# A change to a kernel

A Trainium2 kernel in raw Bass. Each change is traced through the code before it is run; then its result is given, and at the end why.

## The inputs

From the reference program:

~~~python
kernel_name = 'mk_perceiver_d2_seqx_r2_d7f2dc'
~~~

The reference program's inputs, by name, type and shape:

~~~text
x: float32 [1, 512, 512]
ctx_1024: float32 [1, 8192, 512]
mask_S2_ik0: int32 [8192]
L0_xattn_qkv_w: float32 [1536, 512]
L0_xattn_proj_w: float32 [512, 512]
L0_xattn_proj_b: float32 [512]
L0_attn_sin: float32 [2048, 32]
L0_attn_cos: float32 [2048, 32]
L0_attn_decay: float32 [16, 2, 1]
L0_attn_Wq: float32 [512, 512]
L0_attn_Wv: float32 [512, 512]
L0_attn_Wo: float32 [512, 512]
L0_attn_Wg: float32 [512, 512]
L0_attn_ln_g: float32 [512]
L0_attn_ln_b: float32 [512]
L0_ffn_w_gate: float32 [1536, 512]
L0_ffn_w_up: float32 [1536, 512]
L0_ffn_w_down: float32 [512, 1536]
L1_xattn_Wq: float32 [512, 512]
L1_xattn_Wkv: float32 [64, 512]
L1_xattn_Wc: float32 [512, 512]
L1_attn_W_in: float32 [2320, 512]
L1_attn_conv_w: float32 [1280, 4]
L1_attn_conv_b: float32 [1280]
L1_attn_dt_bias: float32 [16]
L1_attn_A_log: float32 [16]
L1_attn_D: float32 [16]
L1_attn_norm_w: float32 [1024]
L1_attn_W_out: float32 [512, 1024]
L1_ffn_w1: float32 [2048, 512]
L1_ffn_conv_w: float32 [2048, 1, 3]
L1_ffn_conv_b: float32 [2048]
L1_ffn_w2: float32 [512, 2048]
~~~

## The kernel

This version passes the check below. Parts that the changes do not touch are left out, as marked.

~~~python
from contextlib import ExitStack
import concourse.bass as bass
from concourse import mybir
F32 = mybir.dt.float32
F16 = mybir.dt.float16
BF16 = mybir.dt.bfloat16
I32 = mybir.dt.int32
U32 = mybir.dt.uint32
ALU = mybir.AluOpType
ACT = mybir.ActivationFunctionType
AX = mybir.AxisListType
RMAX = bass.bass_isa.ReduceOp.max
RADD = bass.bass_isa.ReduceOp.add
P = 128
D = 512
DT = D // P
N = 512
NT = N // P
# ... lines 19 to 24 left out
ROUND = 12582912.0
FF0 = 1536
F0T = FF0 // P
# ... lines 28 to 80 left out
def perceiver_kernel(nc, a, out, stages=6):
    ctx = ExitStack()
    with ctx:
# ... lines 84 to 87 left out
        X = sb("X", [P, NT, D], F32)
        XN = sb("XN", [P, NT, D], F32)
        XT = sb("XT", [P, DT, N], F32)
        IDENT = sb("IDENT", [P, P], F32)
# ... lines 92 to 102 left out
        EPSC = sb("EPSC", [P, 1], F32)
        STATS = sb("STATS", [P, NT, 6], F32)
        MV = sb("MV", [P, NT, 2], F32)
        STD = sb("STD", [P, NT], F32)
        RSTD = sb("RSTD", [P, NT], F32)
        COLS = sb("COLS", [P, 64], F32)
        SM = sb("SM", [P, 64], F32)
        arena = sb("arena", [P, 178 * 256], F32)
        PS = ctx.enter_context(nc.psum_tensor("PS", [P, 8, 512], F32))
        def view(at, shape, dt=F32):
# ... lines 113 to 141 left out
        x_done = sem("x_done")
        out_psum = sem("out_psum")
        ln_stats = sem("ln_stats")
        ln_var = sem("ln_var")
        ln_std = sem("ln_std")
        ln_rstd = sem("ln_rstd")
        ln_xn = sem("ln_xn")
        xt_psum = sem("xt_psum")
        xt_ready = sem("xt_ready")
        dve_order = sem("dve_order")
        settled = sem("settled")
        act_order = sem("act_order")
# ... lines 154 to 187 stand in the diff
                act.copy(XT[:, c, :], PS[:, c, :]).then_inc(xt_ready, 1)
        class Order:
            def __init__(self, eng, s):
                self.eng, self.s, self.n = eng, s, 0
            def add(self, n):
                self.n += n
# ... lines 194 to 200 left out
            def wait(self):
                self.eng.wait_ge(self.s, self.n)
# ... lines 203 to 211 left out
        RUNMAX = view(168 * K, [N])
        COLMAX = view(170 * K, [N])
# ... lines 214 to 221 stand in the diff
        s0_wqk_psum = sem("s0_wqk_psum")
        s0_wqk = sem("s0_wqk")
# ... lines 224 to 245 left out
        s0_z = sem("s0_z")
# ... lines 247 to 252 left out
        def s0_sp(sp):
# ... lines 254 to 262 left out
            sp.dma_start(WVT[:, :, :], a["wvT0"].rearrange("(t p) c -> p t c", p=P)).then_inc(w_in[0], 16)
            sp.dma_start(PROJT[:, :, :], a["projT0"].rearrange("(t p) c -> p t c", p=P)).then_inc(w_in[0], 16)
# ... lines 265 to 296 left out
        def s0_pool(pool, link):
            with pool.Fori(0, PAIRS) as i:
                for b in range(2):
# ... lines 300 to 303 left out
                    pool.tensor_scalar(CHI[:, b], CR[:, b], 1.0, 0.0, ALU.mult, ALU.add).then_inc(s0_hi, 1)
                    pool.wait_ge(s0_hi, c + 1 + AHEAD_SPLIT)
                    pool.tensor_tensor(CLO[:, b], CR[:, b], CHI[:, b], ALU.subtract).then_inc(s0_lo, 1)
# ... lines 307 to 310 left out
            with pool.Fori(0, PAIRS) as i:
                for b in range(2):
                    c = i * 2 + b
                    for j in range(CH):
                        pool.tensor_tensor(ST[:, c * CH + j, :], ST[:, c * CH + j, :], COLMAX,
                                           ALU.subtract).then_inc(s0_shift, 1)
# ... lines 317 to 319 left out
                            pool.wait_ge(s0_pv, c * CH + 1)
                            settle(pool)
# ... lines 322 to 328 stand in the diff
            transpose_x_act(act, 0)
# ... lines 330 to 338 left out
            with act.Fori(0, PAIRS) as i:
                for b in range(2):
                    c = i * 2 + b
                    for j in range(CH):
# ... lines 343 to 347 left out
                        settle(act)
# ... lines 349 to 359 stand in the diff
                dve.wait_ge(s0_q_hi, c + 1)
                dve.scalar_tensor_tensor(out=QLO[:, c, :], in0=PS[:, c, :], scalar=Q_SCALE, in1=QHI[:, c, :],
                                         op0=ALU.mult, op1=ALU.subtract).then_inc(s0_q_lo, 1)
# ... lines 363 to 372 left out
            with dve.Fori(0, PAIRS) as i:
                for b in range(2):
# ... lines 375 to 379 left out
                    for j in range(CH):
                        k = c * CH + j
                        dve.wait_ge(s0_c_hi, k + 1 + AHEAD_TILES)
                        dve.scalar_tensor_tensor(out=CLO[:, b, j, :], in0=CR[:, b, j, :],
                                                 scalar=MASKC[:, b, j:j + 1], in1=CHI[:, b, j, :],
                                                 op0=ALU.mult, op1=ALU.subtract).then_inc(s0_c_lo, 1)
                        dve.wait_ge(s0_p_hi, k + 1)
                        dve.wait_ge(s0_pv, k + 2)
                        dve.tensor_tensor(PLO[:, j, :], ST[:, k, :], PHI[:, j, :],
                                          ALU.subtract).then_inc(s0_p_lo, 1)
                        dve.wait_ge(s0_sum, k + 1)
                        dve.tensor_tensor(PSUMS, PSUMS, ST[:, k, :], ALU.add).then_inc(s0_sum, 1)
            dve.wait_ge(pe_marks, PE_MARK["s0_den"])
            link(dve.reciprocal(COLS[:, 0:NT], PS[:, 4, 0:NT]))
            for t in range(NT):
                dve.tensor_scalar(O[:, t, :], PS[:, t, :], COLS[:, t:t + 1], None, ALU.mult).then_inc(s0_o, 1)
            for p in range(4):
                requantise(dve, link, p)
            dve.wait_ge(bias_in, 16)
# ... lines 399 to 406 stand in the diff
                for d in range(DT):
# ... lines 408 to 414 stand in the diff
                for c in range(DT):
                    ins = pe.matmul(PS[:, e, :], WQK[:, c, e * P:(e + 1) * P], XT[:, c, :],
# ... lines 417 to 460 left out
            pe.wait_ge(w_in[0], 64)
# ... lines 462 to 476 stand in the diff
        Y = view(58 * K, [DT, N])
# ... lines 478 to 489 left out
        def s1_loads(sp):
            for n, name in enumerate(("WvT", "WqT", "WgT", "WoT")):
                sp.dma_start(RW[:, n], a[name].rearrange("(t p) c -> p t c", p=P)).then_inc(w_in[1], 16)
# ... lines 493 to 498 left out
        def s1_act(act, link):
# ... lines 500 to 506 stand in the diff
                    act.wait_ge(raw_in[r % 2], 16 * (r // 2 + 1))
# ... lines 508 to 517 left out
            for e in range(DT):
                act.wait_ge(s1_cent, e + 1)
# ... lines 520 to 527 stand in the diff
                dve.wait_ge(s1_proj, 3 * e + 1)
                dve.tensor_tensor_scan(STATE[:, e, :], LAM[:, e:e + 1].to_broadcast([P, N]), PS[:, (3 * e) % 8, :],
                                       0.0, ALU.mult, ALU.add).then_inc(s1_state, 1)
                dve.wait_ge(s1_state, e + 1)
                dve.wait_ge(s1_proj, 3 * e + 2)
                dve.tensor_tensor(Y[:, e, :], PS[:, (3 * e + 1) % 8, :], STATE[:, e, :],
# ... lines 534 to 537 left out
            for e in range(DT):
                dve.tensor_tensor(Y[:, e, :], Y[:, e, :], PS[:, 4, :], ALU.subtract).then_inc(s1_cent, 1)
            dve.wait_ge(act_marks, ACT_MARK["s1_std"])
            dve.reciprocal(RSTDB, RSTDB).then_inc(dve_marks, 1)
            dve.wait_ge(dve_marks, DVE_MARK["s1_rstd"])
            dve.wait_ge(s1_gate, DT)
            for e in range(DT):
                link(dve.scalar_tensor_tensor(out=Y[:, e, :], in0=Y[:, e, :], scalar=LNG[:, e:e + 1], in1=RSTDB,
                                              op0=ALU.mult, op1=ALU.mult))
                dve.scalar_tensor_tensor(out=Y[:, e, :], in0=Y[:, e, :], scalar=LNB[:, e:e + 1], in1=GATE[:, e, :],
                                         op0=ALU.add, op1=ALU.mult).then_inc(s1_mod, 1)
            requantise(dve, link, 9)
            dve.wait_ge(pool_marks, POOL_MARK["s1_wall"])
            link(dve.tensor_reduce(W_MEAN[:, :], COLS[:, 56:64].rearrange("p (w n) -> p w n", w=2), AX.X, ALU.add))
            link(dve.tensor_scalar(W_MEAN[:, :], W_MEAN[:, :], 1.0 / (FF1 * D), 1e-5, ALU.mult, ALU.max))
# ... lines 553 to 563 stand in the diff
                    g = 3 * e + n
# ... lines 565 to 570 stand in the diff
            pe.wait_ge(s1_y, DT)
            pe.wait_ge(s1_gate, DT)
            for e in range(DT):
                ins = pe.matmul(PS[:, 4, :], MEANW[:, :], Y[:, e, :], start=(e == 0), stop=(e == DT - 1))
# ... lines 575 to 578 left out
            ins.then_inc(pe_marks, 1)
# ... lines 580 to 586 stand in the diff
        GT = view(24 * K, [F0T, N])
        SG = view(48 * K, [F0T, N])
        PIECE = FF0
        PIECES = 3 * F0T * D // PIECE
# ... lines 591 to 594 left out
        FW = view(106 * K, [3, F0T * D])
# ... lines 596 to 598 left out
        DNW = FW[:, 2].rearrange("p (t o) -> p t o", t=F0T)
        TILE_MAG = view(105 * K, [2, F0T])
        SLICES = 3
        PER = F0T // SLICES
        AM = COLS[:, 8:13]
# ... lines 604 to 612 left out
        s2_mag = sem("s2_mag")
        s2_tmag = sem("s2_tmag")
# ... lines 615 to 632 left out
        def requantise(dve, link, p):
            if p < PIECES:
# ... lines 635 to 638 left out
                dve.reciprocal(BRC[:, p, :], BSC[:, p, :]).then_inc(s2_brc, 1)
            if p >= 2:
# ... lines 641 to 643 left out
                link(dve.scalar_tensor_tensor(out=w, in0=w, scalar=ROUND,
                                              in1=BSC[:, p, :].unsqueeze(2).to_broadcast([P, NBLK, QB]),
                                              op0=ALU.subtract, op1=ALU.mult))
# ... lines 647 to 653 left out
        def add_round(act, p):
            act.wait_ge(s2_scaled, p + 1)
            act.activation(FRAW[:, p % 4, :], FRAW[:, p % 4, :], ACT.Copy, bias=ROUND).then_inc(s2_rounded, 1)
        def tiles(v, k):
            return v[:, k * PER:(k + 1) * PER, :]
        def s2_pool(pool, link):
            for n in range(4):
                if n == 1:
                    scale_pieces(pool, 10, PIECES)
                pool.wait_ge(s2_mag, n + 1)
                pool.partition_all_reduce(AR[:, n:n + 1], AM[:, n:n + 1], P, RMAX).then_inc(s2_all, 1)
            pool.wait_ge(s2_scale, 4)
            for k in range(SLICES):
                link(pool.tensor_scalar(tiles(UP, k), tiles(UP, k), RC[:, 3:4], ROUND, ALU.mult, ALU.add))
                pool.tensor_scalar(tiles(UP, k), tiles(UP, k), -ROUND, SC[:, 3:4], ALU.add, ALU.mult).then_inc(s2_up_q, 1)
            pool.wait_ge(s2_mag, 5)
            pool.partition_all_reduce(AR[:, 4:5], AM[:, 4:5], P, RMAX).then_inc(s2_all, 1)
        def take_up(act, start, end):
            for g in range(start, end):
# ... lines 673 to 679 stand in the diff
                act.copy(GT[:, g, :], PS[:, g % 8, :]).then_inc(s2_gt, 1)
# ... lines 681 to 683 left out
            for k in range(SLICES):
                act.activation(tiles(GT, k), tiles(GT, k), ACT.Copy, scale=RC[:, 1:2], bias=ROUND).then_inc(s2_gt_r, 1)
            take_up(act, 0, 3)
            for k in range(SLICES):
                act.wait_ge(s2_gt_q, k + 1)
                act.activation(tiles(SG, k), tiles(GT, k), ACT.Sigmoid).then_inc(s2_sg, 1)
                take_up(act, 3 + k, 4 + k)
            for k in range(SLICES):
                act.wait_ge(s2_sg, k + 1)
                act.activation(tiles(SG, k), tiles(SG, k), ACT.Copy, scale=65536.0, bias=ROUND).then_inc(s2_sg_r, 1)
                take_up(act, 6 + k, 7 + k)
            take_up(act, 9, F0T)
            act.wait_ge(s2_scale, 3)
            for k in range(SLICES):
                act.activation(tiles(GT, k), tiles(GT, k), ACT.Copy, scale=RC[:, 2:3], bias=ROUND).then_inc(s2_p_r, 1)
# ... lines 699 to 704 stand in the diff
                if last is not None:
                    link(dve.tensor_scalar(AR[:, n:n + 1], AR[:, n:n + 1], SC[:, last:last + 1], None, ALU.mult))
                link(dve.tensor_scalar(SC[:, n:n + 1], AR[:, n:n + 1], 1.0 / 32767.0, 1e-12, ALU.mult, ALU.max))
                if last is None:
                    dve.reciprocal(RC[:, n:n + 1], SC[:, n:n + 1]).then_inc(s2_scale, 1)
                else:
                    link(dve.reciprocal(RC[:, n:n + 1], SC[:, n:n + 1]))
# ... lines 712 to 722 stand in the diff
                dve.tensor_scalar(XN[:, t, :], XN[:, t, :], ROUND, SC[:, 0:1], ALU.subtract, ALU.mult).then_inc(ln_xn, 1)
            def tile_magnitude(n, v, g, copied):
                dve.wait_ge(copied, g + 1)
                dve.tensor_reduce(TILE_MAG[:, n, g:g + 1], v[:, g, :], AX.X, ALU.max,
                                  apply_absolute_value=True).then_inc(s2_tmag, 1)
            for g in range(F0T):
# ... lines 729 to 735 stand in the diff
                dve.wait_ge(s2_gt_r, k + 1)
                dve.tensor_scalar(tiles(GT, k), tiles(GT, k), ROUND, SC[:, 1:2], ALU.subtract,
# ... lines 738 to 740 left out
            for k in range(SLICES):
                dve.wait_ge(s2_sg_r, k + 1)
                link(dve.tensor_scalar(tiles(SG, k), tiles(SG, k), ROUND, 65535.0, ALU.subtract, ALU.min))
                link(dve.scalar_tensor_tensor(out=tiles(GT, k), in0=tiles(SG, k), scalar=1.0 / 65536.0, in1=tiles(GT, k),
                                              op0=ALU.mult, op1=ALU.mult))
                dve.tensor_reduce(TILE_MAG[:, 0, k:k + 1], tiles(GT, k), AX.XY, ALU.max,
                                  apply_absolute_value=True).then_inc(s2_tmag, 1)
# ... lines 748 to 759 stand in the diff
                dve.wait_ge(s2_p_r, k + 1)
                dve.wait_ge(s2_up_q, k + 1)
                link(dve.scalar_tensor_tensor(out=tiles(GT, k), in0=tiles(GT, k), scalar=ROUND, in1=tiles(UP, k),
# ... lines 763 to 769 stand in the diff
                dve.wait_ge(s2_h_r, k + 1)
# ... lines 771 to 781 stand in the diff
                    at = n * F0T + g
                    if at >= 8:
                        if at - 8 < F0T:
                            pe.wait_ge(s2_gt, at - 7)
# ... lines 786 to 791 stand in the diff
            pe.wait_ge(s2_w, PIECES)
# ... lines 793 to 802 stand in the diff
        WV1 = view(96 * K, [DT, DH])
# ... lines 804 to 859 left out
        def s3_sp(sp):
# ... lines 861 to 866 left out
            sp.wait_ge(s2_up_psum, F0T)
            with sp.Fori(0, PAIRS) as i:
# ... lines 869 to 872 left out
                sp.wait_ge(x_done, NT * 3)
# ... lines 874 to 876 left out
        def s3_pool(pool, link):
# ... lines 878 to 883 left out
            pool.wait_ge(s2_up_psum, F0T)
            with pool.Fori(0, PAIRS) as i:
                for b in range(2):
# ... lines 887 to 890 left out
                    pool.tensor_scalar(CHI3[:, b], CR3[:, b], 1.0, 0.0, ALU.mult, ALU.add).then_inc(s3_hi, 1)
                    pool.wait_ge(s3_hi, c + 1 + AHEAD_SPLIT)
                    pool.tensor_tensor(CLO3[:, b], CR3[:, b], CHI3[:, b], ALU.subtract).then_inc(s3_lo, 1)
            pool.wait_ge(x_done, NT * 3)
# ... lines 895 to 900 left out
            for u in range(UNITS):
                pool.wait_ge(s3_rs, u + 1)
# ... lines 903 to 909 stand in the diff
                act.copy(QHI3[:, e, :], PS[:, 4 + e, :]).then_inc(s3_q_hi, 1)
                act.wait_ge(s3_q_lo, e + 1)
                act.activation(QS[:, e, :], PS[:, 4 + e, :], ACT.Copy, scale=float(DH) ** -0.5).then_inc(s3_qs, 1)
            for c in range(DT):
                act.wait_ge(s3_memt_psum, c + 1)
                act.copy(MEMT[:, c, :], PS[:, c, :]).then_inc(s3_memt, 1)
            def turn(u):
# ... lines 917 to 920 left out
                act.copy(PTB[:, h % 2, :, t * P:(t + 1) * P],
                         PS[:, 4 + u % 2, :].rearrange("p (m l) -> p m l", m=NT)).then_inc(s3_pt[1], 1)
            for u in range(UNITS + LAG):
                if u < UNITS:
# ... lines 925 to 927 left out
                    act.activation(PB[:, u % 6, :], PS[:, u % 4, :], ACT.Exp, bias=NMAX[:, u:u + 1],
# ... lines 929 to 931 left out
                if u >= LAG + 3 and (u - LAG - 3) % 16 == 15:
                    g = (u - LAG - 3) // 16
                    act.wait_ge(s3_pv, 4 * (g + 1))
# ... lines 935 to 942 stand in the diff
            with dve.Fori(0, PAIRS) as i:
# ... lines 944 to 959 left out
                dve.tensor_scalar(TMID, TMID, -1.0, ROUND, ALU.max, ALU.add).then_inc(s3_whole, 1)
                dve.wait_ge(s3_whole, i + 1)
                dve.tensor_scalar(W12B[:, i, :], TMID, ROUND, None, ALU.subtract).then_inc(s3_tern, 1)
            dve.wait_ge(pool_marks, POOL_MARK["s3_iota"])
            link(dve.tensor_copy(FROM_ENDF, FROM_END))
            link(dve.tensor_reduce(BEST, TOPV.rearrange("p c t -> p t c"), AX.X, ALU.max))
            link(dve.tensor_tensor(TOPI, FROM_ENDF, TOPI, ALU.subtract))
            link(dve.tensor_tensor(TOPV, TOPV, BEST.unsqueeze(1).to_broadcast([P, NCH, NT]), ALU.is_equal))
            link(dve.tensor_tensor(TOPI, TOPI, TOPV, ALU.mult))
            link(dve.tensor_reduce(BEST, TOPI.rearrange("p c t -> p t c"), AX.X, ALU.max))
            dve.tensor_scalar(MEMIDX, BEST, -1.0, float(M), ALU.mult, ALU.add).then_inc(dve_marks, 1)
# ... lines 971 to 980 left out
            for u in range(UNITS + LAG):
                if u < UNITS:
                    dve.wait_ge(s3_logits, u + 1)
                    dve.tensor_reduce(NMAX[:, u:u + 1], PS[:, u % 4, :], AX.X, ALU.max,
                                      negate=True).then_inc(s3_nmax, 1)
                if 1 <= u <= UNITS:
                    dve.wait_ge(s3_p, u)
                    dve.reciprocal(RS3[:, u - 1:u], RS3[:, u - 1:u]).then_inc(s3_rs, 1)
# ... lines 989 to 1002 stand in the diff
            pe.wait_ge(s3_q_lo, DT)
# ... lines 1004 to 1021 left out
            for c in range(DT):
                for t in range(NT):
                    ins = pe.transpose(PS[:, c, t * P:(t + 1) * P], MEM[:, t, c * P:(c + 1) * P], IDENT[:, :])
# ... lines 1025 to 1042 left out
            def turn(u):
# ... lines 1044 to 1046 left out
                for m in range(NT):
                    ins = pe.transpose(PS[:, 4 + u % 2, m * P:(m + 1) * P], PB[:, u % 6, m * P:(m + 1) * P],
                                       IDENT[:, :])
# ... lines 1050 to 1067 left out
            for t in range(NT):
                for c in range(DT):
# ... lines 1070 to 1075 stand in the diff
        CV = view(106 * K, [CVT, N])
        ZG = view(127 * K, [NT, SSM_I])
# ... lines 1078 to 1097 left out
        NLA = view(SMALL + 2816, [SSM_H])
# ... lines 1099 to 1129 left out
        def s4_sp(sp):
            sp.wait_ge(x_done, NT * 4)
# ... lines 1132 to 1134 left out
                sp.dma_start(dst, a[name].partition_broadcast(P)).then_inc(small_in, 16)
        def s4_pool(pool, link):
# ... lines 1137 to 1143 stand in the diff
            link(act.activation(DTE, DTE, ACT.Exp, scale=-1.0))
            act.wait_ge(small_in, 6 * 16)
            link(act.activation(ALOG, ALOG, ACT.Exp))
            act.activation(DTE, DTE, ACT.Ln, bias=1.0).then_inc(act_marks, 1)
            for g in range(CVT + 2):
                if g < CVT:
                    act.wait_ge(s4_conv_psum, g + 1)
                    act.copy(XBC[:, g, 3:], PS[:, g % 4, :]).then_inc(s4_conv_in, 1)
# ... lines 1152 to 1158 left out
            for q in range(NT):
# ... lines 1160 to 1163 left out
                for h in range(SSM_H):
                    act.wait_ge(s4_decay_psum, (SSM_H * q + h) // 4 + 1)
                    ins = act.activation(DECAY[:, h, :], PS[:, 4 + h // 4, (h % 4) * P:(h % 4 + 1) * P], ACT.Exp,
                                         bias=NLA[:, h:h + 1])
# ... lines 1168 to 1173 left out
            act.activation(RMS, MS, ACT.Sqrt, scale=1.0 / SSM_I, bias=EPSC[:, 0:1]).then_inc(act_marks, 1)
            for c in range(IT):
                act.wait_ge(s4_yt_psum, c + 1)
# ... lines 1177 to 1184 stand in the diff
                              DTB.unsqueeze(1).to_broadcast([P, NT, SSM_H]), ALU.add).then_inc(dve_marks, 1)
            dve.wait_ge(act_marks, ACT_MARK["s4_softplus"])
            link(dve.scalar_tensor_tensor(out=DTV, in0=DTV, scalar=0.0, in1=DTE, op0=ALU.max, op1=ALU.add))
# ... lines 1188 to 1190 left out
            for g in range(CVT):
                dve.wait_ge(s4_conv_in, g + 1)
                link(dve.tensor_scalar(CV[:, g, :], XBC[:, g, 0:N], CONVW[:, g, 0:1], CONVB[:, g:g + 1],
                                       ALU.mult, ALU.add))
                for k in range(1, 4):
                    ins = dve.scalar_tensor_tensor(out=CV[:, g, :], in0=XBC[:, g, k:k + N], scalar=CONVW[:, g, k:k + 1],
                                                   in1=CV[:, g, :], op0=ALU.mult, op1=ALU.add)
# ... lines 1198 to 1203 left out
            for q in range(NT):
# ... lines 1205 to 1210 left out
                dve.tensor_tensor(LA[:, 1, :], LA[:, 2, :], LA[:, 0, :], ALU.subtract).then_inc(s4_la, 1)
# ... lines 1212 to 1226 left out
                link(dve.tensor_tensor(YS[:, q, :], PS[:, 0:2, :].rearrange("p a b -> p (a b)"), YS[:, q, :], ALU.add))
                if q:
# ... lines 1229 to 1231 left out
                    link(dve.tensor_tensor(YS[:, q, :], YS[:, q, :], TMP, ALU.add))
# ... lines 1233 to 1238 left out
                dve.tensor_tensor(HS, HS, PS[:, 6:8, :].rearrange("p a b -> p (a b)"), ALU.add).then_inc(s4_hs, 1)
            dve.wait_ge(act_marks, ACT_MARK["s4_rms"])
            link(dve.reciprocal(RMS, RMS))
# ... lines 1242 to 1255 stand in the diff
            for g in range(CVT):
                if g >= 4:
                    pe.wait_ge(s4_conv_in, g - 3)
                for c in range(DT):
                    ins = pe.matmul(PS[:, g % 4, :], WIN[:, c, SSM_I + g * P:SSM_I + (g + 1) * P], XT[:, c, :],
                                    start=(c == 0), stop=(c == DT - 1))
                ins.then_inc(s4_conv_psum, 1)
            for g in range(2 * NT):
# ... lines 1264 to 1266 left out
                for c in range(DT):
                    ins = pe.matmul(PS[:, 4 + half, :], XT[:, c, t * P:(t + 1) * P],
# ... lines 1269 to 1273 left out
            for q in range(NT):
# ... lines 1275 to 1278 left out
                for c in range(IT):
                    pe.transpose(PS[:, c // 4, (c % 4) * P:(c % 4 + 1) * P], CV[:, c, cols], IDENT[:, :])
                pe.transpose(PS[:, 2, 0:P], CV[:, IT, cols], IDENT[:, :])
# ... lines 1282 to 1284 left out
                for g in range(4):
                    for h in range(4):
                        at = PS[:, 4 + g, h * P:(h + 1) * P]
                        pe.matmul(at, IDENTB[:, :], FUTUREB[:, :], start=True, stop=False)
                        ins = pe.matmul(at, DTA[:, q, 4 * g + h:4 * g + h + 1].to_broadcast([P, P]), UPPER[:, :],
# ... lines 1290 to 1308 left out
            for c in range(IT):
                if c >= 4:
                    pe.wait_ge(s4_yt, c - 3)
                for t in range(NT):
                    ins = pe.transpose(PS[:, c % 4, t * P:(t + 1) * P], YS[:, t, c * P:(c + 1) * P], IDENT[:, :])
                ins.then_inc(s4_yt_psum, 1)
            pe.wait_ge(s4_yt, IT)
            for t in range(NT):
                for c in range(IT):
# ... lines 1318 to 1323 stand in the diff
        HT = view(89 * K, [F1T, N + 2])
        CO = view(122 * K, [F1T, N])
# ... lines 1326 to 1333 left out
        XCL = COLS[:, 0:4]
        XSC = COLS[:, 4:8]
# ... lines 1336 to 1344 left out
        def s5_sp(sp):
            sp.wait_ge(x_done, NT * 5)
            sp.dma_start(FCW, a["fconvw"]).then_inc(w_in[5], 16)
            sp.dma_start(FCB, a["fconvb"]).then_inc(w_in[5], 16)
        def s5_pool(pool, link):
            pool.wait_ge(x_done, NT * 5)
            pool.memset(HT[:, :, 0:1], 0.0)
            pool.memset(HT[:, :, N + 1:N + 2], 0.0).then_inc(pool_marks, 1)
# ... lines 1353 to 1359 stand in the diff
            for g in range(F1T):
                act.wait_ge(s5_conv, g + 1)
                act.activation(CO[:, g, :], CO[:, g, :], ACT.Silu).then_inc(s5_silu, 1)
                act.wait_ge(s5_silu, g + 1)
# ... lines 1364 to 1379 stand in the diff
            dve.tensor_copy(ROWSC, PS[:, 4, :]).then_inc(dve_marks, 1)
# ... lines 1381 to 1383 left out
            def magnitude(g):
                dve.wait_ge(s5_habs, g + 1)
                dve.wait_ge(s5_mag, g + 1)
                dve.tensor_tensor(AMX, HABS[:, g % 2, :], AMX, ALU.max).then_inc(s5_mag, 1)
            for g in range(F1T):
# ... lines 1389 to 1391 left out
                link(dve.tensor_scalar(CO[:, g, :], HT[:, g, 0:N], FCW[:, g, 0:1], FCB[:, g:g + 1], ALU.mult, ALU.add))
                link(dve.scalar_tensor_tensor(out=CO[:, g, :], in0=HT[:, g, 1:N + 1], scalar=FCW[:, g, 1:2],
                                              in1=CO[:, g, :], op0=ALU.mult, op1=ALU.add))
                dve.scalar_tensor_tensor(out=CO[:, g, :], in0=HT[:, g, 2:N + 2], scalar=FCW[:, g, 2:3],
                                         in1=CO[:, g, :], op0=ALU.mult, op1=ALU.add).then_inc(s5_conv, 1)
                if g:
                    magnitude(g - 1)
            magnitude(F1T - 1)
# ... lines 1400 to 1402 left out
            link(dve.reciprocal(HSC, AMB))
            link(dve.tensor_scalar(HSC, HSC, 127.0, None, ALU.mult))
            for g in range(F1T):
                link(dve.tensor_tensor(CO[:, g, :], CO[:, g, :], HSC, ALU.mult))
                dve.tensor_scalar(HQ[:, g, :], CO[:, g, :], ROUND, ROUND, ALU.add, ALU.subtract).then_inc(s5_hq, 1)
            dve.wait_ge(pe_marks, PE_MARK["s5_col_psum"])
            link(dve.tensor_scalar(OSC, PS[:, 4, 0:NT], 1.0 / 127.0, W_MEAN[:, 1:2], ALU.mult, ALU.mult))
            for t in range(NT):
                dve.wait_ge(out_psum, NT * 5 + t + 1)
# ... lines 1412 to 1430 stand in the diff
            pe.wait_ge(dve_marks, DVE_MARK["s5_amb2"])
# ... lines 1432 to 1435 left out
            for t in range(NT):
# ... lines 1437 to 1439 left out
                ins.then_inc(out_psum, 1)
# ... lines 1441 to 1448 left out
        def _(sp):
            sp.dma_start(X[:, :, :], a["x"].rearrange("(t p) c -> p t c", p=P)).then_inc(x_in, 16)
            for part in SP_PARTS[:stages]:
                part(sp)
            sp.wait_ge(x_done, NT * stages)
            sp.dma_start(out.rearrange("(t p) c -> p t c", p=P), X[:, :, :]).then_inc(out_done, 16)
# ... lines 1455 to 1494 left out
~~~

## The check

Each version is built for the chip and then run in the instruction-level simulator with its race detector on. The run must end, and the outputs must be finite and agree with the reference within bounds. A version can fail by a data race, a semaphore race, a deadlock, NaN or inf, wrong values, a read of memory that it has not written, or a refusal by the build. The simulator fills memory that was never written with NaN and refuses most reads of bytes that still belong to an earlier tile.

## Change 1, to the kernel above

~~~diff
--- before.py
+++ after.py
@@ -154,34 +154,30 @@
         pool_order = sem("pool_order")
         def settle(eng):
             eng.sem_inc(settled, 1)
-        def layernorm_dve(dve, stage, link, finish=True):
-            if stage:
-                dve.wait_ge(x_done, NT * stage)
-            for t in range(NT):
-                dve.bn_stats(STATS[:, t, :], X[:, t, :]).then_inc(ln_stats, 1)
-            dve.wait_ge(ln_stats, NT * (stage + 1))
-            for t in range(NT):
-                dve.bn_aggr(MV[:, t, :], STATS[:, t, :]).then_inc(ln_var, 1)
-            dve.wait_ge(ln_std, stage + 1)
-            dve.reciprocal(RSTD[:, :], STD[:, :]).then_inc(ln_rstd, 1)
-            dve.wait_ge(ln_rstd, stage + 1)
-            for t in range(NT):
-                ins = dve.tensor_scalar(XN[:, t, :], X[:, t, :], MV[:, t, 0:1], RSTD[:, t:t + 1],
-                                        ALU.subtract, ALU.mult)
-                if finish:
-                    ins.then_inc(ln_xn, 1)
-                else:
-                    ins.then_inc(dve_order, 1)
-                    link.add(1)
-        def layernorm_act(act, stage):
-            act.wait_ge(ln_var, NT * (stage + 1))
-            act.activation(STD[:, :], MV[:, :, 1], ACT.Sqrt, bias=EPSC[:, 0:1]).then_inc(ln_std, 1)
-        def transpose_x_pe(pe, stage):
-            pe.wait_ge(ln_xn, NT * (stage + 1))
+        def norm_tile(dve, stage, t):
+            n = NT * stage + t + 1
+            dve.bn_stats(STATS[:, t, :], X[:, t, :]).then_inc(ln_stats, 1)
+            dve.wait_ge(ln_stats, n)
+            dve.bn_aggr(MV[:, t, :], STATS[:, t, :]).then_inc(ln_var, 1)
+            dve.wait_ge(ln_std, n)
+            dve.reciprocal(RSTD[:, t:t + 1], STD[:, t:t + 1]).then_inc(ln_rstd, 1)
+            dve.wait_ge(ln_rstd, n)
+            return dve.tensor_scalar(XN[:, t, :], X[:, t, :], MV[:, t, 0:1], RSTD[:, t:t + 1],
+                                     ALU.subtract, ALU.mult)
+        def norm_act(act, stage):
+            for t in range(NT):
+                act.wait_ge(ln_var, NT * stage + t + 1)
+                act.activation(STD[:, t:t + 1], MV[:, t, 1:2], ACT.Sqrt, bias=EPSC[:, 0:1]).then_inc(ln_std, 1)
+        def add_tile(dve, stage, t):
+            dve.wait_ge(out_psum, NT * stage + t + 1)
+            dve.tensor_tensor(X[:, t, :], PS[:, 4 + t, :], X[:, t, :], ALU.add).then_inc(x_done, 1)
+            dve.wait_ge(x_done, NT * stage + t + 1)
+        def turn_tile(pe, stage, t):
+            pe.wait_ge(ln_xn, NT * stage + t + 1)
             for c in range(DT):
-                for t in range(NT):
-                    ins = pe.transpose(PS[:, c, t * P:(t + 1) * P], XN[:, t, c * P:(c + 1) * P], IDENT[:, :])
-                ins.then_inc(xt_psum, 1)
+                ins = pe.transpose(PS[:, c, t * P:(t + 1) * P], XN[:, t, c * P:(c + 1) * P], IDENT[:, :])
+                if t == NT - 1:
+                    ins.then_inc(xt_psum, 1)
         def transpose_x_act(act, stage):
             for c in range(DT):
                 act.wait_ge(xt_psum, DT * stage + c + 1)
@@ -214,8 +210,8 @@
         WQ = view(0, [DT, D])
         WK = view(8 * K, [DT, D])
         WQK = view(16 * K, [DT, D])
-        WVT = XN
-        PROJT = XT
+        PROJT = XN
+        WVT = XT
         O = view(0, [NT, D])
         Z = view(8 * K, [DT, D])
         BIAS = view(16 * K, [D])
@@ -322,7 +318,7 @@
                         pool.tensor_scalar(CHI[:, b, j, :], CR[:, b, j, :], MASKC[:, b, j:j + 1], 0.0,
                                            ALU.mult, ALU.add).then_inc(s0_c_hi, 1)
         def s0_act(act, link):
-            layernorm_act(act, 0)
+            norm_act(act, 0)
             for c in range(DT):
                 act.wait_ge(s0_wqk_psum, c + 1)
                 act.copy(WQK[:, c, :], PS[:, 4 + c, :]).then_inc(s0_wqk, 1)
@@ -349,11 +345,13 @@
                         act.copy(PHI[:, j, :], ST[:, k, :]).then_inc(s0_p_hi, 1)
             for c in range(DT):
                 act.wait_ge(s0_z_psum, c + 1)
-                act.copy(Z[:, c, :], PS[:, 4 + c, :]).then_inc(s0_z, 1)
+                act.copy(Z[:, c, :], PS[:, c, :]).then_inc(s0_z, 1)
                 if c:
                     add_round(act, c - 1)
+            norm_act(act, 1)
         def s0_dve(dve, link):
-            layernorm_dve(dve, 0, link)
+            for t in range(NT):
+                norm_tile(dve, 0, t).then_inc(ln_xn, 1)
             dve.wait_ge(mask_in, 16)
             dve.tensor_scalar(MASK[:, :], MASKI[:, :], 0.0, None, ALU.not_equal).then_inc(dve_marks, 1)
             for c in range(DT):
@@ -399,8 +397,8 @@
             for t in range(NT):
                 link(dve.tensor_tensor(X[:, t, :], X[:, t, :], BIAS, ALU.add))
             for t in range(NT):
-                dve.wait_ge(out_psum, t + 1)
-                dve.tensor_tensor(X[:, t, :], PS[:, t, :], X[:, t, :], ALU.add).then_inc(x_done, 1)
+                add_tile(dve, 0, t)
+                norm_tile(dve, 1, t).then_inc(ln_xn, 1)
         def s0_pe(pe):
             pe.wait_ge(w_in[0], 32)
             for c in range(DT):
@@ -408,7 +406,8 @@
                     ins = pe.matmul(PS[:, 4 + c, :], WQ[:, d, c * P:(c + 1) * P], WK[:, d, :],
                                     start=(d == 0), stop=(d == DT - 1))
                 ins.then_inc(s0_wqk_psum, 1)
-            transpose_x_pe(pe, 0)
+            for t in range(NT):
+                turn_tile(pe, 0, t)
             pe.wait_ge(xt_ready, DT)
             pe.wait_ge(s0_wqk, DT)
             for e in range(DT):
@@ -462,15 +461,18 @@
             pe.wait_ge(s0_o, NT)
             for c in range(DT):
                 for t in range(NT):
-                    ins = pe.matmul(PS[:, 4 + c, :], O[:, t, c * P:(c + 1) * P], PROJT[:, t, :],
+                    ins = pe.matmul(PS[:, c, :], O[:, t, c * P:(c + 1) * P], PROJT[:, t, :],
                                     start=(t == 0), stop=(t == NT - 1))
                 ins.then_inc(s0_z_psum, 1)
             pe.wait_ge(s0_z, DT)
             for t in range(NT):
                 for c in range(DT):
-                    ins = pe.matmul(PS[:, t, :], WVT[:, c, t * P:(t + 1) * P], Z[:, c, :],
+                    ins = pe.matmul(PS[:, 4 + t, :], WVT[:, c, t * P:(t + 1) * P], Z[:, c, :],
                                     start=(c == 0), stop=(c == DT - 1))
                 ins.then_inc(out_psum, 1)
+                if t:
+                    turn_tile(pe, 1, t - 1)
+            turn_tile(pe, 1, NT - 1)
         RW = view(18 * K, [4, DT, D])
         STATE = view(50 * K, [DT, N])
         SQ = STATE
@@ -500,7 +502,6 @@
             act.wait_ge(x_done, NT * 1)
             for r in range(2):
                 act.dma_start(WABS[:, r, :], a["w12"][r]).then_inc(raw_in[r], 16)
-            layernorm_act(act, 1)
             transpose_x_act(act, 1)
             for e in range(DT):
                 for r in (2 * e, 2 * e + 1):
@@ -520,8 +521,8 @@
                 act.activation(SQ[:, e, :], Y[:, e, :], ACT.Square).then_inc(s1_sq, 1)
             act.wait_ge(pe_marks, PE_MARK["s1_var"])
             act.activation(RSTDB, PS[:, 5, :], ACT.Sqrt, bias=EPSC[:, 0:1]).then_inc(act_marks, 1)
+            norm_act(act, 2)
         def s1_dve(dve, link):
-            layernorm_dve(dve, 1, link)
             requantise(dve, link, 4)
             dve.wait_ge(w_in[1], 7 * 16)
             for e in range(DT):
@@ -553,11 +554,11 @@
             dve.reciprocal(W_RECIP[:, :].rearrange("p (w n) -> p w n", w=2),
                            W_MEAN[:, :].unsqueeze(2).to_broadcast([P, 2, 4])).then_inc(dve_marks, 1)
             for t in range(NT):
-                dve.wait_ge(out_psum, NT * 1 + t + 1)
-                dve.tensor_tensor(X[:, t, :], PS[:, t, :], X[:, t, :], ALU.add).then_inc(x_done, 1)
+                add_tile(dve, 1, t)
+                link(norm_tile(dve, 2, t))
+                dve.tensor_reduce(TILE_MAG[:, 0, t:t + 1], XN[:, t, :], AX.X, ALU.max,
+                                  apply_absolute_value=True).then_inc(s2_tmag, 1)
         def s1_pe(pe):
-            transpose_x_pe(pe, 1)
-            pe.wait_ge(xt_ready, DT * 2)
             pe.wait_ge(w_in[1], 7 * 16)
             for e in range(DT):
                 for n in range(3):
@@ -565,6 +566,8 @@
                     if g >= 8:
                         pe.wait_ge((s1_state, s1_y, s1_gate)[(g - 8) % 3], (g - 8) // 3 + 1)
                     for c in range(DT):
+                        if g == 0:
+                            pe.wait_ge(xt_ready, DT + c + 1)
                         ins = pe.matmul(PS[:, g % 8, :], RW[:, n, c, e * P:(e + 1) * P], XT[:, c, :],
                                         start=(c == 0), stop=(c == DT - 1))
                     ins.then_inc(s1_proj, 1)
@@ -580,7 +583,7 @@
             pe.wait_ge(s1_mod, DT)
             for t in range(NT):
                 for e in range(DT):
-                    ins = pe.matmul(PS[:, t, :], Y[:, e, t * P:(t + 1) * P], RW[:, 3, e, :],
+                    ins = pe.matmul(PS[:, 4 + t, :], Y[:, e, t * P:(t + 1) * P], RW[:, 3, e, :],
                                     start=(e == 0), stop=(e == DT - 1))
                 ins.then_inc(out_psum, 1)
         UP = view(0, [F0T, N])
@@ -673,7 +676,6 @@
                 act.wait_ge(s2_up_psum, g + 1)
                 act.copy(UP[:, g, :], PS[:, (F0T + g) % 8, :]).then_inc(s2_up, 1)
         def s2_act(act, link):
-            layernorm_act(act, 2)
             transpose_x_act(act, 2)
             for g in range(F0T):
                 act.wait_ge(s2_gt_psum, g + 1)
@@ -699,6 +701,7 @@
             act.wait_ge(s2_scale, 5)
             for k in range(SLICES):
                 act.activation(tiles(GT, k), tiles(GT, k), ACT.Copy, scale=RC[:, 4:5], bias=ROUND).then_inc(s2_h_r, 1)
+            norm_act(act, 3)
         def s2_dve(dve, link):
             def scale_of(n, last=None):
                 dve.wait_ge(s2_all, n + 1)
@@ -712,11 +715,8 @@
                     dve.tensor_scalar(RC[:, n:n + 1], RC[:, n:n + 1], SC[:, last:last + 1], None,
                                       ALU.mult).then_inc(s2_scale, 1)
                 dve.wait_ge(s2_scale, n + 1)
-            def magnitude(n, v):
-                dve.tensor_reduce(AM[:, n:n + 1], v, AX.XY, ALU.max, apply_absolute_value=True).then_inc(s2_mag, 1)
-            layernorm_dve(dve, 2, link, finish=False)
-            link.wait()
-            magnitude(0, XN[:, :, :])
+            dve.wait_ge(s2_tmag, NT)
+            dve.tensor_reduce(AM[:, 0:1], TILE_MAG[:, 0, 0:NT], AX.X, ALU.max).then_inc(s2_mag, 1)
             scale_of(0)
             link(dve.tensor_scalar(XN[:, :, :], XN[:, :, :], RC[:, 0:1], ROUND, ALU.mult, ALU.add))
             for t in range(NT):
@@ -729,7 +729,7 @@
                 tile_magnitude(0, GT, g, s2_gt)
                 if g % 2 and g < 8:
                     requantise(dve, link, 10 + g // 2)
-            dve.wait_ge(s2_tmag, F0T)
+            dve.wait_ge(s2_tmag, NT + F0T)
             dve.tensor_reduce(AM[:, 1:2], TILE_MAG[:, 0, :], AX.X, ALU.max).then_inc(s2_mag, 1)
             scale_of(1)
             for k in range(SLICES):
@@ -748,12 +748,12 @@
                 if k < 2:
                     for g in range(4 + 2 * k, 6 + 2 * k):
                         tile_magnitude(1, UP, g, s2_up)
-            dve.wait_ge(s2_tmag, F0T + 8 + SLICES)
+            dve.wait_ge(s2_tmag, NT + F0T + 8 + SLICES)
             dve.tensor_reduce(AM[:, 2:3], TILE_MAG[:, 0, 0:SLICES], AX.X, ALU.max).then_inc(s2_mag, 1)
             scale_of(2)
             for g in range(8, F0T):
                 tile_magnitude(1, UP, g, s2_up)
-            dve.wait_ge(s2_tmag, 2 * F0T + SLICES)
+            dve.wait_ge(s2_tmag, NT + 2 * F0T + SLICES)
             dve.tensor_reduce(AM[:, 3:4], TILE_MAG[:, 1, :], AX.X, ALU.max).then_inc(s2_mag, 1)
             scale_of(3)
             for k in range(SLICES):
@@ -763,7 +763,7 @@
                                               op0=ALU.subtract, op1=ALU.mult))
                 dve.tensor_reduce(TILE_MAG[:, 1, k:k + 1], tiles(GT, k), AX.XY, ALU.max,
                                   apply_absolute_value=True).then_inc(s2_tmag, 1)
-            dve.wait_ge(s2_tmag, 2 * F0T + 2 * SLICES)
+            dve.wait_ge(s2_tmag, NT + 2 * F0T + 2 * SLICES)
             dve.tensor_reduce(AM[:, 4:5], TILE_MAG[:, 1, 0:SLICES], AX.X, ALU.max).then_inc(s2_mag, 1)
             scale_of(4, last=2)
             for k in range(SLICES):
@@ -771,11 +771,11 @@
                 dve.tensor_scalar(tiles(GT, k), tiles(GT, k), ROUND, SC[:, 4:5], ALU.subtract,
                                   ALU.mult).then_inc(s2_hid, 1)
             for t in range(NT):
-                dve.wait_ge(out_psum, NT * 2 + t + 1)
-                dve.tensor_tensor(X[:, t, :], PS[:, t, :], X[:, t, :], ALU.add).then_inc(x_done, 1)
+                add_tile(dve, 2, t)
+                norm_tile(dve, 3, t).then_inc(ln_xn, 1)
         def s2_pe(pe):
-            transpose_x_pe(pe, 2)
-            pe.wait_ge(xt_ready, DT * 3)
+            for t in range(NT):
+                turn_tile(pe, 2, t)
             for n, (w, psum) in enumerate(((GTW, s2_gt_psum), (UPW, s2_up_psum))):
                 pe.wait_ge(s2_w, 4 * n + 4)
                 for g in range(F0T):
@@ -786,6 +786,8 @@
                         else:
                             pe.wait_ge(s2_up, at - 7 - F0T)
                     for c in range(DT):
+                        if at == 0:
+                            pe.wait_ge(xt_ready, DT * 2 + c + 1)
                         ins = pe.matmul(PS[:, at % 8, :], w[:, c, g * P:(g + 1) * P], XT[:, c, :],
                                         start=(c == 0), stop=(c == DT - 1))
                     ins.then_inc(psum, 1)
@@ -793,10 +795,12 @@
             for g in range(F0T):
                 pe.wait_ge(s2_hid, g // PER + 1)
                 for t in range(NT):
-                    ins = pe.matmul(PS[:, t, :], GT[:, g, t * P:(t + 1) * P], DNW[:, g, :],
+                    ins = pe.matmul(PS[:, 4 + t, :], GT[:, g, t * P:(t + 1) * P], DNW[:, g, :],
                                     start=(g == 0), stop=(g == F0T - 1))
                     if g == F0T - 1:
                         ins.then_inc(out_psum, 1)
+            for t in range(NT):
+                turn_tile(pe, 3, t)
         W12B = view(53 * K, [8, 2048], BF16)
         WQ1 = view(86 * K, [DT, D])
         WK1 = view(94 * K, [DT, P])
@@ -903,7 +907,6 @@
                 pool.tensor_scalar(PB[:, u % 6, :], PB[:, u % 6, :], RS3[:, u:u + 1], 1.0,
                                    ALU.mult, ALU.mult).then_inc(s3_pn, 1)
         def s3_act(act, link):
-            layernorm_act(act, 3)
             transpose_x_act(act, 3)
             for e in range(DT):
                 act.wait_ge(s3_q_psum, e + 1)
@@ -935,8 +938,8 @@
                     act.copy(ATTT[:, g, :], PS[:, 6 + g % 2, :]).then_inc(s3_attt, 1)
             act.wait_ge(s3_pv, ATT_H)
             act.copy(ATTT[:, DT - 1, :], PS[:, 6 + (DT - 1) % 2, :]).then_inc(s3_attt, 1)
+            norm_act(act, 4)
         def s3_dve(dve, link):
-            layernorm_dve(dve, 3, link)
             for e in range(DT):
                 dve.wait_ge(s3_q_hi, e + 1)
                 dve.tensor_tensor(QLO3[:, e, :], PS[:, 4 + e, :], QHI3[:, e, :], ALU.subtract).then_inc(s3_q_lo, 1)
@@ -989,14 +992,14 @@
                 if u >= LAG and (u - LAG) % 2 == 0:
                     turn(u - LAG)
             for t in range(NT):
-                dve.wait_ge(out_psum, NT * 3 + t + 1)
-                dve.tensor_tensor(X[:, t, :], PS[:, 4 + t, :], X[:, t, :], ALU.add).then_inc(x_done, 1)
+                add_tile(dve, 3, t)
+                norm_tile(dve, 4, t).then_inc(ln_xn, 1)
         def s3_pe(pe):
-            transpose_x_pe(pe, 3)
-            pe.wait_ge(xt_ready, DT * 4)
             pe.wait_ge(w_in[3], 64)
             for e in range(DT):
                 for c in range(DT):
+                    if e == 0:
+                        pe.wait_ge(xt_ready, DT * 3 + c + 1)
                     ins = pe.matmul(PS[:, 4 + e, :], WQ1[:, c, e * P:(e + 1) * P], XT[:, c, :],
                                     start=(c == 0), stop=(c == DT - 1))
                 ins.then_inc(s3_q_psum, 1)
@@ -1070,6 +1073,9 @@
                     ins = pe.matmul(PS[:, 4 + t, :], ATTT[:, c, t * P:(t + 1) * P], WC1[:, c, :],
                                     start=(c == 0), stop=(c == DT - 1))
                 ins.then_inc(out_psum, 1)
+                if t:
+                    turn_tile(pe, 4, t - 1)
+            turn_tile(pe, 4, NT - 1)
         WIN = view(0, [DT, PROJ])
         WOUT = view(37 * K, [IT, D])
         XBC = view(85 * K, [CVT, N + 3])
@@ -1137,7 +1143,6 @@
             pool.wait_ge(x_done, NT * 4)
             pool.memset(XBC[:, :, 0:3], 0.0).then_inc(pool_marks, 1)
         def s4_act(act, link):
-            layernorm_act(act, 4)
             transpose_x_act(act, 4)
             act.wait_ge(dve_marks, DVE_MARK["s4_dtb"])
             link(act.activation(DTE, DTV, ACT.Abs))
@@ -1177,8 +1182,8 @@
                 if c == 0:
                     act.wait_ge(small_in, 6 * 16)
                 act.activation(YT[:, c, :], PS[:, c % 4, :], ACT.Copy, scale=NORMW[:, c:c + 1]).then_inc(s4_yt, 1)
+            norm_act(act, 5)
         def s4_dve(dve, link):
-            layernorm_dve(dve, 4, link)
             dve.wait_ge(small_in, 6 * 16)
             dve.wait_ge(pe_marks, PE_MARK["s4_dt_psum"])
             dve.tensor_tensor(DTV, PS[:, 6, 0:NT * SSM_H].rearrange("p (t h) -> p t h", t=NT),
@@ -1242,14 +1247,14 @@
             for q in range(NT):
                 dve.tensor_scalar(YS[:, q, :], YS[:, q, :], RMS[:, q:q + 1], None, ALU.mult).then_inc(s4_yn, 1)
             for t in range(NT):
-                dve.wait_ge(out_psum, NT * 4 + t + 1)
-                dve.tensor_tensor(X[:, t, :], PS[:, 4 + t, :], X[:, t, :], ALU.add).then_inc(x_done, 1)
+                add_tile(dve, 4, t)
+                quantise_row_tile(dve, link, t)
         def s4_pe(pe):
-            transpose_x_pe(pe, 4)
-            pe.wait_ge(xt_ready, DT * 5)
             pe.wait_ge(w_in[4], 2 * 16)
             for t in range(NT):
                 for c in range(DT):
+                    if t == 0:
+                        pe.wait_ge(xt_ready, DT * 4 + c + 1)
                     ins = pe.matmul(PS[:, 6, t * SSM_H:(t + 1) * SSM_H], XT[:, c, t * P:(t + 1) * P],
                                     WIN[:, c, PROJ - SSM_H:PROJ], start=(c == 0), stop=(c == DT - 1))
             ins.then_inc(pe_marks, 1)
@@ -1318,6 +1323,9 @@
                     ins = pe.matmul(PS[:, 4 + t, :], YT[:, c, t * P:(t + 1) * P], WOUT[:, c, :],
                                     start=(c == 0), stop=(c == IT - 1))
                 ins.then_inc(out_psum, 1)
+                if t:
+                    turn_tile(pe, 5, t - 1)
+            turn_tile(pe, 5, NT - 1)
         W1B = view(53 * K, [DT, FF1], BF16)
         W2B = view(69 * K, [F1T, D], BF16)
         XQT = view(85 * K, [DT, N], BF16)
@@ -1353,7 +1361,6 @@
             pool.wait_ge(s5_mag, F1T + 1)
             pool.partition_all_reduce(AMB, AMX, P, RMAX).then_inc(pool_marks, 1)
         def s5_act(act, link):
-            layernorm_act(act, 5)
             for c in range(DT):
                 act.wait_ge(xt_psum, DT * 5 + c + 1)
                 act.copy(XQT[:, c, :], PS[:, c, :]).then_inc(xt_ready, 1)
@@ -1364,16 +1371,15 @@
                 if g >= 2:
                     act.wait_ge(s5_mag, g)
                 act.activation(HABS[:, g % 2, :], CO[:, g, :], ACT.Abs).then_inc(s5_habs, 1)
+        def quantise_row_tile(dve, link, t):
+            link(norm_tile(dve, 5, t))
+            link(dve.tensor_reduce(XCL[:, t:t + 1], XN[:, t, :], AX.X, ALU.max, apply_absolute_value=True))
+            link(dve.tensor_scalar(XCL[:, t:t + 1], XCL[:, t:t + 1], 1e-5, None, ALU.max))
+            link(dve.reciprocal(XSC[:, t:t + 1], XCL[:, t:t + 1]))
+            link(dve.tensor_scalar(XSC[:, t:t + 1], XSC[:, t:t + 1], 127.0, None, ALU.mult))
+            link(dve.tensor_scalar(XN[:, t, :], XN[:, t, :], XSC[:, t:t + 1], ROUND, ALU.mult, ALU.add))
+            dve.tensor_scalar(XN[:, t, :], XN[:, t, :], ROUND, None, ALU.subtract).then_inc(ln_xn, 1)
         def s5_dve(dve, link):
-            layernorm_dve(dve, 5, link, finish=False)
-            link.wait()
-            link(dve.tensor_reduce(XCL, XN[:, :, :], AX.X, ALU.max, apply_absolute_value=True))
-            link(dve.tensor_scalar(XCL, XCL, 1e-5, None, ALU.max))
-            link(dve.reciprocal(XSC, XCL))
-            link(dve.tensor_scalar(XSC, XSC, 127.0, None, ALU.mult))
-            for t in range(NT):
-                link(dve.tensor_scalar(XN[:, t, :], XN[:, t, :], XSC[:, t:t + 1], ROUND, ALU.mult, ALU.add))
-                dve.tensor_scalar(XN[:, t, :], XN[:, t, :], ROUND, None, ALU.subtract).then_inc(ln_xn, 1)
             dve.tensor_scalar(XINV, XCL, 1.0 / 127.0, W_MEAN[:, 0:1], ALU.mult, ALU.mult).then_inc(dve_marks, 1)
             dve.wait_ge(w_in[5], 32)
             dve.wait_ge(pe_marks, PE_MARK["s5_row_psum"])
@@ -1412,19 +1418,19 @@
                 dve.scalar_tensor_tensor(out=X[:, t, :], in0=PS[:, t, :], scalar=OSC[:, t:t + 1], in1=X[:, t, :],
                                          op0=ALU.mult, op1=ALU.add).then_inc(x_done, 1)
         def s5_pe(pe):
-            transpose_x_pe(pe, 5)
             pe.wait_ge(dve_marks, DVE_MARK["s5_xinv"])
             for t in range(NT):
                 ins = pe.matmul(PS[:, 4, t * P:(t + 1) * P], XINV[:, t:t + 1].to_broadcast([P, P]), IDENT[:, :],
                                 start=True, stop=True)
             ins.then_inc(pe_marks, 1)
-            pe.wait_ge(xt_ready, DT * 6)
             pe.wait_ge(s3_tern, 8)
             pe.wait_ge(dve_marks, DVE_MARK["s5_row"])
             for g in range(F1T):
                 if g >= 8:
                     pe.wait_ge(s5_h, g - 7)
                 for c in range(DT):
+                    if g == 0:
+                        pe.wait_ge(xt_ready, DT * 5 + c + 1)
                     ins = pe.matmul(PS[:, g % 8, :], W1B[:, c, g * P:(g + 1) * P], XQT[:, c, :],
                                     start=(c == 0), stop=(c == DT - 1))
                 ins.then_inc(s5_h_psum, 1)
~~~

### Trace

1. Inventory, in diff order.
 - Helpers: whole-stage layernorm and transpose become `norm_tile`, `norm_act`, `add_tile`, `turn_tile`. `ln_std` and `ln_rstd` now count 4 per stage, not 1; `ln_stats`, `ln_var`, `ln_xn` and `xt_psum` keep 4.
 - Stage 0: `PROJT = XN`, `WVT = XT` (swapped); Z goes to banks 0-3, the output to banks 4-7.
 - Stages 0, 2, 3: adds are fused with the next stage's norm; PE transposes the next stage's tiles into banks 0-3.
 - Stage 1: output in banks 4-7; stage 2's norm and `TILE_MAG[:, 0, t]`, plus 4 on `s2_tmag`.
 - Stage 2: output in banks 4-7, `s2_tmag` waits raised by NT.
 - Stage 4: `quantise_row_tile` writes `XN`, `XCL`, `XSC`.
 - Stages 1-5: the single `xt_ready` wait becomes a wait per chunk in the first group.

2. Counters in `norm_tile`. Stage 0, t=0: n=1; `ln_stats` to 1, wait 1; `ln_var` to 1; ACT waits `ln_var` 1 and raises `ln_std` to 1. Stage 1, t=2: n=7, with six earlier increments of each. Stage 5, t=3: n=24. Each wait can be met only by the n-th increment, because DVE does not issue tile n+1 before it has passed tile n. `tensor_scalar` reads `MV` and `RSTD` after waits on `ln_std` and `ln_rstd`, so the same-engine read-after-write, which the Trainium skill's Vector page calls unsafe without a semaphore, is covered. No printed line waits on `ln_std` or `ln_rstd` with the old count.

3. Does `ln_xn` stay at 4 per stage? Stages 0, 1, 3 and 4 increment on the norm's result. Stage 2 gives the norm to `link` and increments only on the quantised `XN` write; stage 5 does so at the end of `quantise_row_tile`. So `turn_tile(pe, 2, 0)` waits 9, reached only after quantising. Stage 5, t=3 waits 24, the last one. `xt_psum` rises only at `t == NT - 1`, when bank c holds all four column blocks.

4. The swap in stage 0. Could a DMA hit `XT` or `XN` while still read? The two `dma_start` lines stand together with no wait between, so whatever protected both buffers lies before both; those lines are left out, but swapping destinations after the same waits changes no ordering. PE's `wait_ge(w_in[0], 64)` covers both loads.
 Overwriting: `norm_tile(dve, 1, 0)` writes `XN[:, 0]`, that is `PROJT`, after `out_psum` 1; every Z matmul precedes that on PE, whose matmuls complete in program order. ACT writes `XT` (`WVT`) after `xt_psum` 5, which comes with tile 3's transposes, after all the output matmuls. With the old names `XN` would have held `WVT`, still being read; the swap is what removes that.

5. Banks in stage 0. Z in banks 0-3: DVE read these for `O`, and PE has waited `s0_o` NT. Output in banks 4-7: `PS[:, 4, 0:NT]` was read by the linked reciprocal before `O`. Transposes for stage 1 go to banks 0-3 after `pe.wait_ge(s0_z, DT)`, so ACT's Z copies are done. Meanwhile DVE reads banks 4-7 only, and ACT reads bank c after its last transpose. No shared bank.

6. Deadlock over the interleaving? PE: output 0, output 1, turn 0 (waits `ln_xn` 5), output 2, turn 1, output 3, turn 2, turn 3. DVE: add 0 needs `out_psum` 1, norm 0, then add 1 needs `out_psum` 2, already issued before turn 0. ACT reaches `norm_act(act, 1)` after the Z copies and `add_round` 0 to 2, which depend on DVE's requantise 0-2, all before the adds. ACT's `x_done` 4 wait stands after `norm_act(1)`, so it holds nothing back. This drains.

7. Stage 1. First group: g=0 writes bank 0 after `xt_ready` 5, so ACT's copy of bank 0 is finished; g=1 in bank 1 follows the c=3 wait (8). Output banks 4-7: bank 4 mean (read before `s1_cent`), bank 5 variance (`s1_std` mark), banks 6 and 7 from e=2 (`s1_state`, `s1_y`). PE waits `s1_mod` DT, which DVE reaches after `s1_std` and `s1_gate` DT. Banks 0-3, later overwritten by stage 2's transposes, were read by g=8..11 users, all before `s1_mod`.

8. `TILE_MAG` is now written during stage 1 at byte 105 K, 96 bytes. Does a stage 1 buffer still live there? `RW` runs 18 K to 50 K and `Y` 58 K to 66 K, the operands PE still reads; `FW` starts at 106 K. Other stage 1 views are in left-out lines, but `LNG`, `LNB`, `GATE` and `RSTDB` are last read before `s1_mod`. The requantise buffers live through stage 2 too, where `TILE_MAG` was already used. Nothing printed overlaps.

9. Counts on `s2_tmag`: 4 from stage 1; after the GT loop 4+12=16; then four UP tiles in partly hidden lines and four in the k<2 loop, plus 3: 27 = NT+F0T+8+SLICES; four more UP tiles: 31 = NT+2*F0T+SLICES; then 34. Each wait is shifted by exactly 4. The early `tensor_reduce` on `TILE_MAG[:, 0, 0:NT]` waits 4 and is consumed through `scale_of(0)` before GT tiles overwrite it. Its result is the same maximum as before.

10. Stage 2 output in banks 4-7: at=20..23 were read by ACT through `s2_up`, and `s2_hid` 1 depends on all UP magnitudes. `turn_tile(pe, 3, 3)` waits `ln_xn` 16, after all four adds, so stage 3's write to bank 4 is safe.

11. Stage 3 and 4. Stage 3's transposes overwrite banks 0-3, the logits; the exps reading them precede the P transposes and values feeding `ATTT`. If `ATTT` were an alias of `XN`, norm 4 would race; its definition is left out and no printed line says so. Stage 4: `pe.wait_ge(s4_yt, IT)` frees banks 0-3. Stage 4's first write to bank 6 follows `ln_xn` 20, after the stage 3 adds.

12. Stage 5. `XCL[:, t:t+1]`, `XSC` and each `XN` step are linked; per-column arithmetic equals the old. `XINV` reads `XCL` after links. `quantise_row_tile` and `TILE_MAG` are closures called after definition, judging by `SP_PARTS` at the end. g=0 waits `xt_ready` 21 to 24 before reading each `XQT` chunk and writing bank 0. XINV's bank 4 was read by add 0, before `ln_xn` 24.

13. Removed `x_done` waits in the layernorms: `add_tile` waits `x_done` NT*stage+t+1 before `bn_stats` reads X. ACT's arena writes now hang on `xt_psum`, behind `ln_xn` and every add.

14. Weighing. No fault follows from printed lines. The riskiest access is the norm's early write of `XN` while PE still runs output matmuls; in stage 0 it is closed by `PROJT = XN` being read only before `s0_z`. Hidden aliases of `XN` or `XT` in stages 3 and 4 remain the residual risk. A pass is forecast.

Verdict before the run: it passes the check (chance of passing: 85 in 100).

### Result

The version passed the check.

## Why change 1 passed

A near version failed with a data race:

~~~text
RaceCondition: Single-core race (core 0)
WRITE(XN) without proper synchronization with prior op READ(XN) which is PE instruction #1617, but this WRITE is only synchronized with PE instructions through #1616.
Prior Instruction I-4123 :  PE Matmult out=[dt.float32@PS_set+2560:[[4096, 128], [1, 512]]] in=[dt.float32@arena_set+2048:[[45568, 128], [1, 512]], dt.float32@XN_set+128:[[2048, 128], [1, 128]]] start_tensor_calc=True stop_tensor_calc=False tile_size=(128, 128) tile_position=(0, 0) 
[cut]
~~~

From that version to this one:

~~~diff
--- before.py
+++ after.py
@@ -211,6 +211,6 @@
         WK = view(8 * K, [DT, D])
         WQK = view(16 * K, [DT, D])
-        WVT = XN
-        PROJT = XT
+        PROJT = XN
+        WVT = XT
         O = view(0, [NT, D])
         Z = view(8 * K, [DT, D])
~~~

The weak point is the early write of `XN`. `add_tile(dve, 0, t)` is now followed by `norm_tile(dve, 1, t)`, so `XN[:, 0, :]` is written once `out_psum` reaches 1, with three output groups still to run on PE.

`PROJT = XN` and `WVT = XT` keep this safe. `PROJT` is read only by the Z matmuls, which precede the first `out_psum` on PE, and the Trainium skill's TensorE page says matmuls complete in program order. `WVT` in `XT` is overwritten only by `act.copy(XT[:, c, :], PS[:, c, :])`, after an `xt_psum` raised in tile 3's transposes, behind every output matmul.

The near version kept `WVT = XN`. Its message names a matmul with its output at `PS_set+2560`, which is bank 5, so `PS[:, 4 + t, :]` with t=1. `XN_set+128` is `WVT[:, 0, 128:256]`, and `arena_set+2048` is Z at 8 K bytes. The write is synchronized through #1616, likely the last matmul of t=0, and the read is #1617. The writing instruction is not printed; it is likely `norm_tile(dve, 1, 0)`.

By the code, that version's t=2 group also came after PE's wait for `ln_xn` 5, so it would read normalised data as weights (not run on a chip).

The trace in hindsight. The forecast was right. Step 4 decided it: it placed the `XN` write after the Z matmuls and the `XT` write after the output matmuls, and said what the old names would have broken, which the near version's message bears out. The wait before the two weight loads in step 4, the other stage 1 views in step 8, the `ATTT` alias in step 11 and the call order in step 12 rested on left-out lines. The pass settles these for the simulator's check only; nothing here was run on a chip.

To carry over. When a stage's normalisation is moved up into the previous stage's output loop, check each alias of the buffer it writes: that alias must have no read left once the first output tile is signalled, unless the write of those bytes waits for that read.
